# A change to a kernel

A Trainium2 kernel in Tile. Each change is traced through the code before it is run; then its result is given, and at the end why.

## The inputs

The reference program's inputs, by name, type and shape:

~~~text
L0_attn_a_x: float32 [4, 512, 128]
L0_attn_a_q_w: float32 [16, 64, 128]
L0_attn_a_q_b: float32 [16, 1, 64]
L0_attn_a_k_w: float32 [16, 64, 128]
L0_attn_a_k_b: float32 [16, 1, 64]
L0_attn_a_v_w: float32 [16, 64, 128]
L0_attn_a_v_b: float32 [16, 1, 64]
L0_attn_a_l_w: float32 [128, 1024]
L0_attn_a_l_b: float32 [1, 128]
L0_attn_b_w_attn: float32 [384, 128]
L0_attn_b_w_proj: float32 [128, 128]
L0_ffn_Wr: float32 [128, 16]
L0_ffn_Wg: float32 [16, 128, 64]
L0_ffn_Wu: float32 [16, 128, 64]
L0_ffn_Wd: float32 [16, 64, 128]
L0_ffn_Sg: float32 [128, 128]
L0_ffn_Su: float32 [128, 128]
L0_ffn_Sd: float32 [128, 128]
L1_attn_a_slope_rate: float32 [8, 1, 1]
L1_attn_a_qkvu_w: float32 [512, 128]
L1_attn_a_qkvu_b: float32 [512]
L1_attn_a_out_w: float32 [128, 128]
L1_attn_a_out_b: float32 [128]
L1_attn_a_theta: float32 [8, 1, 16]
L1_attn_b_w_norm_in: float32 [128]
L1_attn_b_w_norm_out: float32 [128]
L1_attn_b_router_w1: float32 [128, 64]
L1_attn_b_router_w2: float32 [64, 3]
L1_attn_b_router_b2: float32 [3]
L1_attn_b_ttt_w1: float32 [128, 32]
L1_attn_b_ttt_b1: float32 [32]
L1_attn_b_ttt_w2: float32 [32, 32]
L1_attn_b_ttt_b2: float32 [32]
L1_attn_b_lambdas: float32 [8]
L1_attn_b_slr_wq1: float32 [128, 32]
L1_attn_b_slr_wq2: float32 [128, 32]
L1_attn_b_slr_wk1: float32 [128, 32]
L1_attn_b_slr_wk2: float32 [128, 32]
L1_attn_b_slr_wv: float32 [128, 32]
L1_attn_b_slr_wo: float32 [32, 128]
L1_attn_b_slr_lam: float32 []
L1_attn_b_landmarks: float32 [64, 128]
L1_attn_b_mix_w: float32 [256, 128]
L1_attn_b_bus_compress: float32 [128, 128]
L1_attn_b_bus_expand: float32 [128, 128]
L1_attn_b_bus_publish: float32 [128, 128]
L1_ffn_W1: float32 [512, 128]
L1_ffn_b1: float32 [512]
L1_ffn_W2: float32 [128, 512]
L1_ffn_b2: float32 [128]
L2_attn_a_Wq: float32 [128, 128]
L2_attn_a_bq: float32 [128]
L2_attn_a_Wk: float32 [128, 128]
L2_attn_a_bk: float32 [128]
L2_attn_a_Wv: float32 [128, 128]
L2_attn_a_bv: float32 [128]
L2_attn_a_Wo: float32 [128, 128]
L2_attn_a_bo: float32 [128]
L2_attn_a_beta: float32 [1]
L2_attn_b_in_proj_w: float32 [512, 128]
L2_attn_b_conv_w: float32 [256, 4]
L2_attn_b_conv_b: float32 [256]
L2_attn_b_x_proj_w: float32 [96, 256]
L2_attn_b_dt_proj_w: float32 [256, 64]
L2_attn_b_dt_proj_b: float32 [256]
L2_attn_b_A_log: float32 [256, 16]
L2_attn_b_D: float32 [256]
L2_attn_b_out_proj_w: float32 [128, 256]
L2_ffn_gate_w: float32 [8, 128]
L2_ffn_gate_b: float32 [8]
L2_ffn_w1: float32 [8, 128, 176]
L2_ffn_b1: float32 [8, 176]
L2_ffn_w3: float32 [8, 128, 176]
L2_ffn_b3: float32 [8, 176]
L2_ffn_w2: float32 [8, 176, 128]
L2_ffn_b2: float32 [8, 128]
L2_ffn_sw1: float32 [128, 176]
L2_ffn_sb1: float32 [176]
L2_ffn_sw3: float32 [128, 176]
L2_ffn_sb3: float32 [176]
L2_ffn_sw2: float32 [176, 128]
L2_ffn_sb2: float32 [128]
L3_attn_a_qkv_w: float32 [128, 384]
L3_attn_a_qkv_b: float32 [384]
L3_attn_a_out_w: float32 [128, 128]
L3_attn_a_out_b: float32 [128]
L3_attn_b_in_proj_w: float32 [128, 512]
L3_attn_b_conv_w: float32 [256, 1, 4]
L3_attn_b_conv_b: float32 [256]
L3_attn_b_x_proj_w: float32 [256, 96]
L3_attn_b_dt_proj_w: float32 [64, 256]
L3_attn_b_dt_proj_b: float32 [256]
L3_attn_b_A_log: float32 [256, 16]
L3_attn_b_D_param: float32 [256]
L3_attn_b_out_proj_w: float32 [256, 128]
L3_ffn_wf: float32 [128, 128]
L3_ffn_uf: float32 [128, 128]
L3_ffn_bf: float32 [128]
L3_ffn_wi: float32 [128, 128]
L3_ffn_ui: float32 [128, 128]
L3_ffn_bi: float32 [128]
L3_ffn_wc: float32 [128, 128]
L3_ffn_uc: float32 [128, 128]
L3_ffn_bc: float32 [128]
L3_ffn_wo: float32 [128, 128]
L3_ffn_uo: float32 [128, 128]
L3_ffn_bo: float32 [128]
L3_ffn_in_c: float32 [128]
~~~

## The kernel

This version passes the check below. Parts that the changes do not touch are left out, as marked.

~~~python
from contextlib import ExitStack
import numpy as np
import concourse.bacc as bacc
import concourse.bass as bass
import concourse.tile as tile
from concourse import mybir
# ... lines 7 to 12 stand in the diff
PSUM = bass.MemoryType.PSUM
P = 128
B, S, D = 4, 512, 128
NT = B * S
NC = NT // P
CB = S // P
NEG = -1.0e30
FIRST = ("L0a", "L0f", "L0b")
SECOND = ("L1a", "L1f", "L1b")
LATE = ("L2a", "L2f", "L2b", "L3a", "L3f", "L3b")
class Pack:
    def __init__(self):
        self.groups = {}
        self.at = {}
# ... lines 27 to 34 left out
        self.at[name] = (group, off, a.shape)
    def row(self, name, a, part="rows"):
        a = np.asarray(a).reshape(-1)
        rows = self.rows[part]
        self.row_at[name] = (part, sum(x.size for x in rows), a.size)
        rows.append(a)
# ... lines 41 to 90 left out
    for n, at in (("q", 0), ("k", 128)):
# ... lines 92 to 98 left out
    for n, at in (("q", 0), ("k", 128)):
# ... lines 100 to 104 left out
    wide = np.arange(256)
    wide = np.where(wide % 32 < 16, wide // 32 * 16 + wide % 32, -1)
# ... lines 107 to 197 left out
class Plan:
    def __init__(self):
        self.todo = {}
    def at(self, n, f, *a):
        self.todo.setdefault(n, []).append((f, a))
    def run(self, n):
        for f, a in self.todo.pop(n, []):
            f(*a)
class Net:
    def __init__(self, ctx, tc, pk, dram):
        self.ctx, self.tc, self.nc, self.pk = ctx, tc, tc.nc, pk
        nc = self.nc
# ... lines 210 to 224 stand in the diff
        self.load(second, *SECOND)
        self.ident = cp.tile([P, P], F32, name="ident")
# ... lines 227 to 236 stand in the diff
            self.w[g] = pool.tile([P, a.shape[1]], F32, name="w_" + g)
            self.nc.sync.dma_start(self.w[g], a)
    def load_rows(self, pool, part):
        a = self.dram[part]
        self.rows[part] = pool.tile([P, a.shape[1]], F32, name=part)
        self.nc.sync.dma_start(self.rows[part], a.partition_broadcast(P))
    def load_late(self):
        if "L2a" not in self.w:
            late = self.ctx.enter_context(self.tc.tile_pool(name="late", bufs=1))
            self.load(late, *LATE)
            self.load_rows(late, "late")
    def W(self, name):
        g, off, (r, c) = self.pk.at[name]
        return self.w[g][:r, off : off + c]
    def row(self, name):
        part, off, n = self.pk.row_at[name]
        return self.rows[part][:, off : off + n]
    def mm(self, out, lhsT, rhs, start=True, stop=True, pin=False):
        i = self.nc.tensor.matmul(out, lhsT, rhs, start=start, stop=stop)
        if pin:
            self.tc.keep_in_program_order(i)
    def tr(self, out, in_, pin=True):
        i = self.nc.tensor.transpose(out, in_, self.ident)
# ... lines 260 to 297 stand in the diff
        iota = self.row("iota16")[:, :n].unsqueeze(1).to_broadcast(shape)
        cur = sp.tile(shape, F32, name="t2_cur")
        nc.vector.tensor_copy(cur, p)
        for _ in range(2):
            m = sp.tile([P, NC], F32, name="t2_m")
            c = sp.tile(shape, F32, name="t2_c")
            nc.vector.tensor_reduce(m, cur, AX.X, ALU.max)
            nc.vector.tensor_tensor(c, cur, m.unsqueeze(2).to_broadcast(shape), ALU.not_equal)
# ... lines 306 to 312 left out
    def softmax_tok(self, sp, logits, n):
        nc = self.nc
        shape = [P, NC, n]
# ... lines 316 to 322 left out
        nc.vector.reciprocal(z, z)
        nc.vector.tensor_tensor(e, e, z.unsqueeze(2).to_broadcast(shape), ALU.mult)
        return e
    def L0a(self):
        nc, tc = self.nc, self.tc
        LAG = 6
        with (
            tc.tile_pool(name="l0a_s", bufs=1) as sp,
# ... lines 331 to 337 stand in the diff
            v, q, k, z, es, vz, pc, ct = {}, {}, {}, {}, {}, {}, {}, {}
            def query(m):
                b, pr = divmod(m, 8)
                ps = pp.tile([P, S], F32, tag="mm", name="ps_q")
# ... lines 342 to 346 left out
                ps = pp.tile([P, S], F32, tag="mm", name="ps_k")
# ... lines 348 to 350 left out
            def value(b, c):
# ... lines 352 to 355 left out
                at = b * S + j * P
                ps = pp.tile([P, S], F32, tag="mm", name="ps_v")
                self.mm(ps, xT[:, at : at + P], vw[:, hs], pin=True)
                nc.vector.tensor_tensor(v[b][:, j, hs], ps, vb[:, hs], ALU.add)
            def scores(n):
# ... lines 361 to 370 left out
                for hh in range(2):
                    nc.scalar.activation(
# ... lines 373 to 375 left out
                        bias=mx[:, hh : hh + 1],
# ... lines 377 to 391 left out
                    pc[m] = pp.tile([P, S], F32, tag="ctx", name="ps_c")
# ... lines 393 to 407 left out
            def output(b, j):
                po = pp.tile([P, D], F32, tag="mm", name="ps_o")
                for pr in range(8):
                    self.mm(
                        po,
                        ct[8 * b + pr][:, j * P : j * P + P],
                        lw[:, pr * D : pr * D + D],
                        start=pr == 0,
                        stop=pr == 7,
                        pin=True,
# ... lines 418 to 429 stand in the diff
                for c in range(8):
                    plan.at(32 * (b - 1) + 4 * c + 2, value, b, c)
            for n in range(32 * B + LAG + 16):
                if n < 32 * B:
                    scores(n)
# ... lines 435 to 444 stand in the diff
        )
        sel = sp.tile([P, n, wide], F32, name="sel")
        nc.vector.tensor_copy(sel, quarter[:, :n].unsqueeze(2).to_broadcast([P, n, wide]))
        sel = sel.rearrange("p e f -> p (e f)")
        cw = sp.tile([P, NC, 4, 32], F32, name="cw")
        nc.gpsimd.memset(cw, 0.0)
        nc.gpsimd.memset(cw[:, :, :, n : n + 1], 1.0)
        cwT = sp.tile([P, NT], F32, name="cwT")
        hc, po = {}, {}
        plan = Plan()
        def turn(b):
            tok = cw[:, CB * b : CB * b + CB].rearrange("p c r q -> p c (r q)")
            self.transposed(pp, "u", cwT[:, b * S : b * S + S], tok, pin=True)
        def weigh(b, k):
            m = min(4, weighed - 4 * k)
            ps = pp.tile([P, 4, S], F32, tag="c", name="ps_c", bufs=1)
            for r in range(m):
                at = (4 * k + r) * P
                rs = slice(32 * r, 32 * r + 32)
# ... lines 464 to 468 left out
        def output(b, k):
            if k == 0:
                po[b] = pp.tile([P, CB, D], F32, tag="mm", name="ps_o")
            for j in (2 * k, 2 * k + 1):
                for m in range(NH):
                    r = last if m == NH - 1 else P
                    self.mm(
                        po[b][:, j],
                        hc[b][:r, m, j * P : j * P + P],
                        w2[:r, m * D : m * D + D],
                        start=m == 0,
                        stop=bias is None and m == NH - 1,
                        pin=True,
                    )
                if bias is not None:
                    at = b * S + j * P
                    self.mm(po[b][:, j], cwT[: n + 1, at : at + P], bias, start=False, pin=True)
            if k == 1:
                self.add_to_x(b, po[b])
        for b in range(B):
            for k in range((weighed + 3) // 4):
                at = max(NH * b + min(4 * k + 4, weighed), LAG + 2 * k)
                plan.at(at, weigh, b, k)
# ... lines 492 to 503 stand in the diff
                    turn(b)
            plan.run(m)
    def L0f(self):
        nc, tc = self.nc, self.tc
        with (
            tc.tile_pool(name="l0f_s", bufs=1) as sp,
# ... lines 510 to 516 stand in the diff
                for c in range(NC):
                    self.mm(pl[:, c], xT[:, c * P : c * P + P], self.W("f0_wr"), pin=True)
                pr = self.softmax_tok(sp, pl, 16)
                t2 = self.top2(sp, pr, pr, 16)
                nc.vector.tensor_copy(
                    cw[:, :, :, 0:16], t2.unsqueeze(2).to_broadcast([P, NC, 4, 16])
                )
            def hidden(b, m, hc):
                xb, cs = xT[:, b * S : b * S + S], slice(m * P, m * P + P)
                pg = pp.tile([P, S], F32, tag="mm", name="ps_g")
                self.mm(pg, wg[:, cs], xb, pin=True)
                pu = pp.tile([P, S], F32, tag="u", name="ps_u")
                self.mm(pu, wu[:, cs], xb, pin=True)
# ... lines 530 to 536 stand in the diff
        NK, DROP = 448, S - 391
# ... lines 538 to 552 stand in the diff
            tri = sp.tile([P, P], F32, name="tri")
# ... lines 554 to 571 left out
            ):
                imp = pi.tile([P, S], F32, name="imp")
                steps = [(b, g, j) for b in range(B) for g in range(4) for j in (3, 2, 1, 0)]
                def weights(n):
# ... lines 576 to 579 left out
                    for t in range(2):
# ... lines 581 to 597 left out
                        for u in range(2):
                            nc.scalar.activation(
# ... lines 600 to 602 left out
                                bias=mx[:, u : u + 1],
# ... lines 604 to 620 left out
                last = None
                for n in range(64):
# ... lines 623 to 625 left out
                    last = now
# ... lines 627 to 631 left out
            vt = [sp.tile([P, CB, 16, 32], F32, name=f"v{n}") for n in range(2)]
# ... lines 633 to 654 left out
            with (
                tc.tile_pool(name="l0b_p2", bufs=3, space=PSUM) as pp,
                tc.tile_pool(name="l0b_p3", bufs=1, space=PSUM) as po_,
            ):
# ... lines 659 to 680 left out
                    pt = po_.tile([P, CB, P], F32, tag="mm", name="ps_t")
# ... lines 682 to 686 left out
                    pv = po_.tile([P, CB, 16, 8], F32, tag="mm", name="ps_v")
# ... lines 688 to 723 left out
                def divide(n, ot):
                    b, g, _ = split(n)
                    if g == 0:
                        o[b] = rp.tile([P, CB, 16, 8], F32, tag="o", name="o", bufs=2)
                    pt = po_.tile([P, CB, 4, 32], F32, tag="mm", name="ps_ot")
# ... lines 729 to 740 left out
                def turn(n, b):
                    oT = rp.tile([P, S], F32, tag="oT", name="oT", bufs=2)
                    self.transposed(
                        po_, "mm", oT, o[b].rearrange("p j h d -> p j (h d)"), pin=True
                    )
                    plan.at(n + LAG + 4, project, b, oT)
                def project(b, oT):
                    px = po_.tile([P, CB, D], F32, tag="mm", name="ps_x")
# ... lines 749 to 773 left out
        with self.tc.tile_pool(name="l1a_t", bufs=2) as tp:
# ... lines 775 to 792 left out
    def L1a(self):
        nc, tc = self.nc, self.tc
# ... lines 795 to 801 stand in the diff
            nc.gpsimd.affine_select(
# ... lines 803 to 823 left out
            nc.vector.tensor_tensor(sl, sl, head.unsqueeze(1).to_broadcast([P, 2, 4]), ALU.mult)
            past = sp.tile([P, 2], F32, name="past")
            nc.vector.tensor_reduce(past, sl, AX.X, ALU.add)
            rp = es.enter_context(tc.tile_pool(name="l1a_r", bufs=2))
            vt = [sp.tile([P, CB, 8, 32], F32, name=f"v{n}") for n in range(2)]
            wt = [sp.tile([P, 2, CB, 4, 32], F32, name=f"w{n}") for n in range(2)]
            for t in vt + wt:
                nc.gpsimd.memset(t, 0.0)
            vb = self.row("a1_vb").rearrange("p (h d) -> p h d", h=8)
# ... lines 833 to 838 stand in the diff
                        self.mm(ps, self.W(f"a1_{n}w")[:, g * P : g * P + P], xT[:, bs], pin=True)
                        t = rp.tile([P, S], F32, tag=n, name="qk", bufs=4)
                        nc.scalar.activation(t, ps, AF.Silu, bias=self.W(f"a1_{n}b")[:, g : g + 1])
                        nc.gpsimd.tensor_tensor(t, t, trig[g], ALU.mult)
                        qk[n, g, b] = t
                ps = pp.tile([P, CB, 8, 16], F32, tag="mm", name="ps_v")
# ... lines 845 to 855 left out
                    ps = pp.tile([P, S], F32, tag="mm", name="ps_u")
# ... lines 857 to 860 left out
            def others(b):
# ... lines 862 to 864 left out
                    ps = pp.tile([P, CB, P], F32, tag="mm", name="ps_tb")
# ... lines 866 to 868 left out
                ps = pp.tile([P, 2, CB, 4, 16], F32, tag="mm", name="ps_st")
# ... lines 870 to 874 left out
                st = rp.tile([P, 2, CB, 4, 16], F32, name="st")
# ... lines 876 to 942 left out
            def output(b):
                pm = pp.tile([P, CB], F32, tag="mm", name="ps_m")
                for j in range(CB):
                    for g in range(2):
                        self.mm(
                            pm[:, j : j + 1],
                            sq[b][:, g, j * P : j * P + P],
                            self.ones[:, 0:1],
                            start=g == 0,
                            stop=g == 1,
                            pin=True,
                        )
                px = pp.tile([P, CB, D], F32, tag="mm", name="ps_x")
                for j in range(CB):
                    for g in range(2):
                        self.mm(
                            px[:, j],
                            gt[b][:, g, j * P : j * P + P],
                            self.W("a1_ow")[:, g * P : g * P + P],
                            start=g == 0,
                            stop=g == 1,
# ... lines 964 to 977 stand in the diff
                    others(b)
                    within(b)
                if b > 0:
                    output(b - 1)
# ... lines 982 to 985 left out
    def ternary(self):
# ... lines 987 to 991 left out
        ):
            for n in ("w1", "w2"):
# ... lines 994 to 997 left out
                ps = pp.tile([P, 1], F32, name="ps" + n)
# ... lines 999 to 1002 left out
                nc.vector.scalar_tensor_tensor(w, w, h, t, ALU.is_gt, ALU.subtract)
                self.quant[n] = w
    def L1f(self):
# ... lines 1006 to 1008 left out
        w1, w2 = self.quant["w1"], self.quant["w2"]
        with (
            tc.tile_pool(name="l1f_s", bufs=1) as sp,
# ... lines 1012 to 1019 stand in the diff
                    self.mm(ps, w1[:, m * P : m * P + P], xT[:, b * S : b * S + S])
                    nc.scalar.activation(h[:, m], ps, AF.Relu, bias=self.W("f1_b1")[:, m : m + 1])
                po = pp.tile([P, CB, D], F32, tag="o", name="ps_o")
                for j in range(CB):
                    for m in range(4):
                        self.mm(
                            po[:, j],
                            h[:, m, j * P : j * P + P],
                            w2[:, m * D : m * D + D],
# ... lines 1029 to 1035 stand in the diff
        m = sp.tile([r, 1], F32, name=name + "_m")
        z = sp.tile([r, 1], F32, name=name + "_z")
        nc.vector.tensor_reduce(m, ps, AX.X, ALU.max, negate=True)
        nc.vector.tensor_scalar(m, m, scale, None, ALU.mult)
        nc.scalar.activation(out, ps, AF.Exp, bias=m, scale=scale, accum_out=z)
        nc.vector.reciprocal(z, z)
# ... lines 1042 to 1060 stand in the diff
                )
# ... lines 1062 to 1104 left out
            for b in range(B):
                bs = slice(b * S, b * S + S)
# ... lines 1107 to 1111 left out
                    ps = pp.tile([64, S], F32, tag="mm", name="ps_qk")
# ... lines 1113 to 1138 left out
                    ps = pp.tile([P, CB, P], F32, tag="mm", name="ps_aT")
# ... lines 1140 to 1147 left out
                ps = pp.tile([P, S], F32, tag="mm", name="ps_slr")
# ... lines 1149 to 1154 left out
                ps = pp.tile([P, CB, D], F32, tag="mm", name="ps_o")
# ... lines 1156 to 1162 left out
                ms = rp.tile([P, CB], F32, name="ms")
# ... lines 1164 to 1170 stand in the diff
                    )
                ob = out[:, CB * b : CB * b + CB]
                nc.gpsimd.tensor_tensor(ob, y, x0[:, CB * b : CB * b + CB], ALU.add)
                ps = pp.tile([P, 1], F32, tag="sm", name="ps_mean")
                for j in range(CB):
                    self.mm(ps, ob[:, j], self.ones[:, 0:1], start=j == 0, stop=j == CB - 1)
# ... lines 1177 to 1183 left out
            for b in range(B):
                ctx = rp.tile([P, P], F32, name="ctx")
                nc.vector.tensor_copy(ctx, cur[:, b : b + 1].to_broadcast([P, P]))
                ps = pp.tile([P, D], F32, tag="sm", name="ps_be")
                self.mm(ps, ctx, self.W("b1_be"))
                ob = out[:, CB * b : CB * b + CB]
                xb = self.x[:, CB * b : CB * b + CB]
                nc.gpsimd.tensor_tensor(xb, xb, ob, ALU.add)
# ... lines 1192 to 1197 stand in the diff
            tc.tile_pool(name="l2a_s", bufs=1) as sp,
# ... lines 1199 to 1211 stand in the diff
                    ps = pp.tile([P, S], F32, tag="mm", name="ps_1")
                    self.mm(ps, self.W(f"a2_{n}w"), xb)
                    t = rp.tile([P, S], F32, tag="t", name="t")
                    nc.scalar.activation(t, ps, AF.Identity, bias=self.W(f"a2_{n}b"))
                    ps = pp.tile([P, S], F32, tag="mm2", name="ps_2")
                    self.mm(ps, self.W(f"a2_{n}ow"), xb)
                    nc.vector.scalar_tensor_tensor(
                        t, ps, self.W(f"a2_{n}ob"), t, ALU.add, ALU.subtract
# ... lines 1220 to 1223 left out
                ps = pp.tile([P, S], F32, tag="mm", name="ps_v")
# ... lines 1225 to 1244 left out
                nc.vector.reciprocal(den, den)
                nc.vector.tensor_tensor(num, num, den, ALU.mult)
# ... lines 1247 to 1253 stand in the diff
        with (
            tc.tile_pool(name="l2f_s", bufs=1) as sp,
# ... lines 1256 to 1262 stand in the diff
                pl = pp.tile([P, NC, 8], F32, tag="u", name="ps_l")
                for c in range(NC):
                    self.mm(pl[:, c], xT[:, c * P : c * P + P], self.W("f2_gw"), pin=True)
                pr = self.softmax_tok(sp, pl, 8)
                bi = sp.tile([P, NC, 8], F32, name="bi")
                gb = self.row("f2_gb").unsqueeze(1).to_broadcast([P, NC, 8])
                nc.vector.tensor_tensor(bi, pr, gb, ALU.add)
                t2 = self.top2(sp, bi, pr, 8)
                nc.vector.tensor_copy(cw[:, :, :, 0:8], t2.unsqueeze(2).to_broadcast([P, NC, 4, 8]))
            def hidden(b, m, hc):
                n = P if m < NH - 1 else 48
                xb, cs = xT[:, b * S : b * S + S], slice(m * P, m * P + n)
                p1 = pp.tile([P, S], F32, tag="mm", name="ps_1")
                self.mm(p1[:n], w1[:, cs], xb, pin=True)
                p3 = pp.tile([P, S], F32, tag="u", name="ps_3")
                self.mm(p3[:n], w3[:, cs], xb, pin=True)
                t = rp.tile([P, S], F32, name="t")
                nc.scalar.activation(t[:n], p1[:n], AF.Identity, bias=b1[:n, m : m + 1])
                nc.vector.scalar_tensor_tensor(
                    t[:n], p3[:n], b3[:n, m : m + 1], t[:n], ALU.add, ALU.mult
# ... lines 1283 to 1297 stand in the diff
            am = sp.tile([P, 32], F32, name="am")
# ... lines 1299 to 1301 left out
            nc.gpsimd.tensor_tensor(
                wc,
                w["in"][:, :256].unsqueeze(1).to_broadcast([P, 4, 256]),
                self.row(g + "_cw").rearrange("p (i c) -> p i c", i=4),
# ... lines 1306 to 1326 left out
            u, sz, dl, du, br, cr = {}, {}, {}, {}, {}, {}
            def bank(name):
# ... lines 1329 to 1334 stand in the diff
                    for i in (3, 2, 1, 0):
                        self.mm(
                            ps[:, 3 - i :],
                            wc[:, i, c * P : c * P + P],
                            xT[:, xb : xb + S - 3 + i],
# ... lines 1340 to 1349 left out
                for c in range(2):
                    ps = bank("ps_z")
                    self.mm(
                        ps,
                        w["in"][:, 256 + c * P : 256 + c * P + P],
                        xT[:, xb : xb + S],
# ... lines 1356 to 1358 left out
                    if c == 0:
                        yield
                u[b] = rp.tile([P, 2, S], F32, name="u")
# ... lines 1362 to 1367 stand in the diff
                cr[b] = rp.tile([P, S], F32, name="cr")
                def project(out, at, n):
                    ps = bank("ps_d")
                    for c in range(2):
                        self.mm(
                            ps[:n],
                            w["xp"][:, c * 320 + at : c * 320 + at + n],
# ... lines 1375 to 1382 left out
                dl[b] = rp.tile([P, 2, S], F32, name="dl")
                du[b] = rp.tile([P, 2, S], F32, name="du")
                e, w1, ln = (rp.tile([P, 2, S], F32, name=n, bufs=1) for n in ("e", "w1", "ln"))
                for c in range(2):
# ... lines 1387 to 1389 left out
                    nc.vector.tensor_scalar(dl[b][:, c], ps, db, 0.0, ALU.add, ALU.max)
                    nc.scalar.activation(e[:, c], ps, AF.Abs, bias=db)
# ... lines 1392 to 1404 stand in the diff
                project(cr[b], 192, P)
                yield
            plan = Plan()
# ... lines 1408 to 1418 left out
            def decay(n):
                b, c, i, h = place(n)
                da[n] = pp.tile([P, 2, S], F32, tag="dl", name="ps_dl", bufs=2)
                spread_over(da[n], dl, n)
                for t in range(2):
                    at = 16 * c + 4 * (2 * t + h) + i
                    nc.scalar.activation(
                        da[n][:, t], da[n][:, t], AF.Exp, scale=am[:, at : at + 1]
                    )
            def scan(n):
# ... lines 1429 to 1436 stand in the diff
                )
                for t in range(2):
                    nc.vector.tensor_tensor_scan(
# ... lines 1440 to 1446 stand in the diff
                b, c, i, _ = place(n)
# ... lines 1448 to 1462 left out
                if n % 8 == 6:
# ... lines 1464 to 1472 stand in the diff
                    for c in range(2):
                        self.mm(
                            ps[:, j],
                            y[b][:, c, j * P : j * P + P],
                            w["ow"][:, c * D : c * D + D],
                            start=c == 0,
                            stop=c == 1,
                            pin=True,
                        )
                self.add_to_x(b, ps)
            for _ in prepare(0):
                pass
            decay(0)
            for n in range(16 * B + 14):
                if n < 16 * B:
# ... lines 1488 to 1491 left out
                    if b + 1 < B:
# ... lines 1493 to 1502 stand in the diff
        nc, tc = self.nc, self.tc
# ... lines 1504 to 1510 stand in the diff
                out=tri,
# ... lines 1512 to 1518 left out
            tri8 = tri.unsqueeze(1).to_broadcast([P, 8, P])
# ... lines 1520 to 1534 left out
            vb = self.row("a3_vb").unsqueeze(1).to_broadcast([P, CB, D])
            bias = self.W("a3_b")
            one = self.ones[:, 0:1].to_broadcast([P, S])
# ... lines 1538 to 1543 stand in the diff
                    t = rp.tile([P, S], F32, tag=f"f{n}", name="f")
                    ex = rp.tile([P, S], F32, name="ex")
                    bn = bias[:, n : n + 1]
                    nc.scalar.activation(ex, ps, AF.Exp, bias=bn)
# ... lines 1548 to 1550 left out
                ps = pp.tile([P, CB, D], F32, tag="mm", name="ps_v")
# ... lines 1552 to 1565 left out
                ps = pp.tile([P, CB - 1, P], F32, tag="mm", name="ps_tb")
# ... lines 1567 to 1573 left out
                ps = pp.tile([P, CB - 1, P], F32, tag="mm", name="ps_st")
# ... lines 1575 to 1588 left out
            def within(b):
                for i in range(4):
                    sc = [pp.tile([P, 2, CB, P], F32, tag="sc", name="ps_s") for _ in range(2)]
                    for j in range(CB):
                        js = slice(j * P, j * P + P)
                        for r_ in range(4):
                            rs = slice(32 * r_, 32 * r_ + 32)
# ... lines 1596 to 1607 left out
            def sums(b):
                pn = pp.tile([P, S], F32, tag="n", name="ps_n", bufs=1)
                self.mm(pn, same, kc[b], pin=True)
                po = pp.tile([P, S], F32, tag="o", name="ps_o", bufs=1)
# ... lines 1612 to 1627 left out
                nc.vector.reciprocal(r[b], r[b])
                nc.vector.tensor_tensor(r[b], r[b], po, ALU.mult)
            def output(b):
# ... lines 1631 to 1637 stand in the diff
                    past(b)
                    within(b)
                if b > 0:
                    output(b - 1)
# ... lines 1642 to 1647 left out
    def L3f(self):
        nc, tc = self.nc, self.tc
        with (
            tc.tile_pool(name="l3f_s", bufs=1) as sp,
# ... lines 1652 to 1661 stand in the diff
                    ps = pp.tile([P, S], F32, tag="g" + n, name="ps_g")
                    self.mm(ps, self.W("f3_w" + n), xb, stop=False)
                    self.mm(ps, self.W("f3_u" + n), c, start=False)
                    gates[n] = rp.tile([P, S], F32, tag="g" + n, name="gate")
                    nc.scalar.activation(gates[n], ps, fn, bias=self.W("f3_b" + n))
                nc.vector.tensor_tensor(gates["f"], gates["f"], c, ALU.mult)
                nc.gpsimd.tensor_tensor(gates["i"], gates["i"], gates["c"], ALU.mult)
                nc.vector.tensor_tensor(c, gates["f"], gates["i"], ALU.add)
            bo = self.row("f3_bo").unsqueeze(1).to_broadcast([P, CB, D])
            for b in range(B):
                po = pp.tile([P, CB, D], F32, tag="mm", name="ps_o")
                for j in range(CB):
                    at = b * S + j * P
                    self.mm(po[:, j], xT[:, at : at + P], self.W("f3_wo"), stop=False)
                    self.mm(po[:, j], c[:, j * P : j * P + P], self.W("f3_uo"), start=False)
                h = rp.tile([P, CB, D], F32, name="h")
                nc.vector.tensor_tensor(h, po, bo, ALU.add)
# ... lines 1679 to 1684 stand in the diff
    "L2a", "L2f", "L2b", "L2f",
    "L3a", "L3f", "L3b", "L3f",
)
def kernel(**inputs):
# ... lines 1689 to 1691 left out
    dram = {
        n: nc.dram_tensor(n, a.shape, mybir.dt.from_np(a.dtype), kind="ExternalInput").ap()
        for n, a in arrays.items()
    }
# ... lines 1696 to 1702 stand in the diff
            if not s.startswith(("L0", "L1")):
                net.second.close()
            getattr(net, s)()
        o = out.rearrange("b (j p) d -> p (b j) d", p=P)
        net.first.close()
        net.second.close()
        for b in range(B):
            nc.sync.dma_start(o[:, CB * b : CB * b + CB], net.x[:, CB * b : CB * b + CB])
    r = run_bass_kernel_spmd(nc, [arrays], core_ids=[0])
    return r.results[0]["out"]
~~~

## The check

Each version is built for the chip and then run in the instruction-level simulator with its race detector on. The run must end, and the outputs must be finite and agree with the reference within bounds. A version can fail by a data race, a semaphore race, a deadlock, NaN or inf, wrong values, a read of memory that it has not written, or a refusal by the build. The simulator fills memory that was never written with NaN and refuses most reads of bytes that still belong to an earlier tile. Tile gives a tile its slot at its first write; tiles of one tag take their slots in the order in which the code first writes them, while other ready work may be reordered; a deadlock over slots is found when the kernel is built. The race detector takes semaphore waits and drains, with what follows from them, as order. Queue order serves between TensorE's matmuls and transposes, except in the row-tile case below; on another engine it does not order a compute instruction's write after an earlier compute instruction's read, whatever the distance. It also counts as data races, when nothing orders them, two engines on one PSUM bank and 32-partition quadrant, reads included; two matmuls from different row tiles of one tiling mode into one bank and quadrant; and two Pool instructions in which different Q7 cores both read or both write the same 16 partitions, the cores being counted from each operand's start partition. A wait on an engine's compute instruction covers its earlier compute instructions. Most reads of SBUF or PSUM bytes last written under another tensor's name are refused, padding included.

## Change 1, to the kernel above

~~~diff
--- before.py
+++ after.py
@@ -7,6 +7,7 @@
 from concourse.bass_utils import run_bass_kernel_spmd
 from concourse.masks import make_identity
 F32 = mybir.dt.float32
+I32 = mybir.dt.int32
 AF = mybir.ActivationFunctionType
 ALU = mybir.AluOpType
 AX = mybir.AxisListType
@@ -210,15 +211,18 @@
         cp = ctx.enter_context(tc.tile_pool(name="const", bufs=1))
         self.cp = cp
         self.x = cp.tile([P, NC, D], F32, name="x")
+        self.xn = cp.tile([P, NC, D], F32, name="xn")
+        self.ln = ctx.enter_context(tc.tile_pool(name="ln", bufs=2))
         x_in = dram["x"].rearrange("b (j p) d -> p (b j) d", p=P)
         for b in range(B):
             nc.sync.dma_start(self.x[:, CB * b : CB * b + CB], x_in[:, CB * b : CB * b + CB])
         self.w, self.dram = {}, dram
-        self.second, self.first = ExitStack(), ExitStack()
+        self.second, self.first, self.zeroth = ExitStack(), ExitStack(), ExitStack()
         second = self.second.enter_context(tc.tile_pool(name="second", bufs=1, side="right"))
         first = self.first.enter_context(tc.tile_pool(name="first", bufs=1, side="right"))
+        zeroth = self.zeroth.enter_context(tc.tile_pool(name="zeroth", bufs=1, side="right"))
         self.load(cp, "const")
-        self.load(first, *FIRST[:1])
+        self.load(zeroth, *FIRST[:1])
         self.rows = {}
         self.load_rows(cp, "rows")
         self.load(first, *FIRST[1:])
@@ -227,10 +231,9 @@
         make_identity(nc, self.ident)
         self.ones = cp.tile([P, P], F32, name="ones")
         nc.gpsimd.memset(self.ones, 1.0)
-        self.eps = {}
-        for n, v in (("1e-5", 1e-5), ("1e-6", 1e-6), ("f32", 1.1920929e-07)):
-            self.eps[n] = cp.tile([P, 1], F32, name="eps" + n.replace("-", "_"))
-            nc.gpsimd.memset(self.eps[n], v)
+        self.final = False
+        for b in range(B):
+            self.norm(b)
     def load(self, pool, *groups):
         for g in groups:
             a = self.dram["w_" + g]
@@ -260,38 +263,57 @@
         if pin:
             self.tc.keep_in_program_order(i)
     def rsqrt(self, out, in_, eps, scale=1.0):
-        self.nc.scalar.activation(out, in_, AF.Sqrt, bias=self.eps[eps], scale=scale)
-        self.nc.vector.reciprocal(out, out)
+        nc = self.nc
+        v, t = (self.ln.tile(list(out.shape), F32, tag=f"{n}{out.shape[1]}", name=n) for n in "vt")
+        nc.vector.tensor_scalar(v, in_, scale, eps, ALU.mult, ALU.add)
+        bits = out.bitcast(I32)
+        nc.vector.tensor_scalar(bits, v.bitcast(I32), 1, None, ALU.arith_shift_right)
+        nc.vector.tensor_scalar(bits, bits, -1.0, float(0x5F3759DF), ALU.mult, ALU.add)
+        for _ in range(4):
+            nc.vector.scalar_tensor_tensor(t, out, -0.5, out, ALU.mult, ALU.mult)
+            nc.vector.tensor_tensor(t, t, v, ALU.mult)
+            nc.vector.scalar_tensor_tensor(out, t, 1.5, out, ALU.add, ALU.mult)
     def transposed(self, pp, tag, outT, tok, pin=False):
         ps = pp.tile([P, CB, P], F32, tag=tag, name="ps_tr")
         for j in range(CB):
             self.tr(ps[:, j], tok[:, j], pin)
         self.nc.scalar.copy(outT, ps.rearrange("p j t -> p (j t)"))
-    def norm(self, sp, pp, keep=False):
+    def norm(self, b):
         nc = self.nc
-        xT = sp.tile([P, NT], F32, name="xT")
-        with self.tc.tile_pool(name="ln", bufs=1) as lp:
-            st = lp.tile([P, NC, 6], F32, name="ln_st")
-            mv = lp.tile([P, NC, 2], F32, name="ln_mv")
-            rs = lp.tile([P, NC], F32, name="ln_rs")
-            xn = (sp if keep else lp).tile([P, NC, D], F32, name="xn")
-            for c in range(NC):
-                nc.vector.bn_stats(st[:, c], self.x[:, c])
-                nc.vector.bn_aggr(mv[:, c], st[:, c])
-            self.rsqrt(rs, mv[:, :, 1], "1e-5")
-            for c in range(NC):
-                nc.vector.tensor_scalar(
-                    xn[:, c], self.x[:, c], mv[:, c, 0:1], rs[:, c : c + 1], ALU.subtract, ALU.mult
-                )
-            for b in range(B):
-                self.transposed(pp, "mm", xT[:, b * S : b * S + S], xn[:, CB * b : CB * b + CB])
-        return (xn, xT) if keep else xT
-    def add_to_x(self, b, ps, bias=None):
+        st = self.ln.tile([P, CB, 6], F32, name="ln_st")
+        mv = self.ln.tile([P, CB, 2], F32, name="ln_mv")
+        rs = self.ln.tile([P, CB], F32, name="ln_rs")
+        for j in range(CB):
+            nc.vector.bn_stats(st[:, j], self.x[:, CB * b + j])
+        for j in range(CB):
+            nc.vector.bn_aggr(mv[:, j], st[:, j])
+        self.rsqrt(rs, mv[:, :, 1], 1e-5)
+        for j in range(CB):
+            nc.vector.tensor_scalar(
+                self.xn[:, CB * b + j],
+                self.x[:, CB * b + j],
+                mv[:, j, 0:1],
+                rs[:, j : j + 1],
+                ALU.subtract,
+                ALU.mult,
+            )
+    def turn(self, pp, xT, b, tag="mm"):
+        self.transposed(
+            pp, tag, xT[:, b * S : b * S + S], self.xn[:, CB * b : CB * b + CB], pin=True
+        )
+    def add_bias(self, row):
+        for b in range(B):
+            xb = self.x[:, CB * b : CB * b + CB]
+            self.nc.gpsimd.tensor_tensor(
+                xb, xb, self.row(row).unsqueeze(1).to_broadcast([P, CB, D]), ALU.add
+            )
+    def add_to_x(self, b, ps):
         xb = self.x[:, CB * b : CB * b + CB]
         self.nc.vector.tensor_tensor(xb, xb, ps, ALU.add)
-        if bias is not None:
-            bb = self.row(bias).unsqueeze(1).to_broadcast([P, CB, D])
-            self.nc.gpsimd.tensor_tensor(xb, xb, bb, ALU.add)
+        self.done(b)
+    def done(self, b):
+        if not self.final:
+            self.norm(b)
     def top2(self, sp, p, probs, n):
         nc = self.nc
         shape = [P, NC, n]
@@ -331,7 +353,8 @@
             tc.tile_pool(name="l0a_r", bufs=3) as rp,
             tc.tile_pool(name="l0a_p", bufs=2, space=PSUM) as pp,
         ):
-            xT = self.norm(sp, pp)
+            xT = sp.tile([P, NT], F32, name="xT")
+            self.add_bias("a0_lb")
             qw, kw, vw, lw = (self.W("a0_" + n) for n in ("qw", "kw", "vw", "lw"))
             qb, kb, vb = self.W("a0_qb"), self.W("a0_kb"), self.row("a0_vb")
             plan = Plan()
@@ -418,12 +441,16 @@
                     )
                 xj = self.x[:, CB * b + j]
                 nc.vector.tensor_tensor(xj, xj, po, ALU.add)
-                nc.gpsimd.tensor_tensor(xj, xj, self.row("a0_lb"), ALU.add)
+                if j == CB - 1:
+                    self.done(b)
+            self.turn(pp, xT, 0)
             query(0)
             key(0)
             for c in range(8):
                 value(0, c)
             for m in range(1, 8 * B):
+                if m % 8 == 6 and m < 8 * B - 2:
+                    plan.at(4 * m - 25, self.turn, pp, xT, m // 8 + 1)
                 plan.at(4 * m - 4, query, m)
                 plan.at(4 * m - 3, key, m)
             for b in range(1, B):
@@ -435,10 +462,10 @@
                 if 0 <= n - LAG < 32 * B:
                     sums(n - LAG)
                 plan.run(n)
-    def experts(self, pools, NH, last, weighed, n, wide, gates, hidden, w2, bias=None):
+    def experts(self, pools, xT, NH, last, weighed, n, wide, gates, hidden, w2, bias=None):
         nc = self.nc
         sp, rp, pp = pools
-        LAG = 9
+        LAG = 12
         quarter = sp.tile([P, 32], F32, name="quarter")
         nc.vector.tensor_reduce(
             quarter, self.ident.rearrange("p (r q) -> p q r", r=4), AX.X, ALU.add
@@ -492,12 +519,15 @@
             at = max(at, NH * b + NH - 1) + 2
             plan.at(at, output, b, 0)
             plan.at(at + 1, output, b, 1)
-        gates(cw)
         for m in range(NH * B + 4):
             if m < NH * B:
                 b, k = divmod(m, NH)
                 if k == 0:
                     hc[b] = rp.tile([P, NH, S], F32, name="hc", bufs=2)
+                if m < B:
+                    self.turn(pp, xT, m)
+                if m == B:
+                    gates(cw)
                 hidden(b, k, hc[b])
             if m == LAG - 1:
                 for b in range(B):
@@ -510,7 +540,7 @@
             tc.tile_pool(name="l0f_r", bufs=3) as rp,
             tc.tile_pool(name="l0f_p", bufs=2, space=PSUM) as pp,
         ):
-            xT = self.norm(sp, pp)
+            xT = sp.tile([P, NT], F32, name="xT")
             wg, wu, wd = self.W("f0_Wg"), self.W("f0_Wu"), self.W("f0_Wd")
             def gates(cw):
                 pl = pp.tile([P, NC, 16], F32, tag="u", name="ps_l")
@@ -530,7 +560,7 @@
                 sg = rp.tile([P, S], F32, name="sg")
                 nc.scalar.activation(sg, pg, AF.Silu)
                 nc.vector.tensor_tensor(hc[:, m], sg, pu, ALU.mult)
-            self.experts((sp, rp, pp), 9, P, 8, 16, 64, gates, hidden, wd)
+            self.experts((sp, rp, pp), xT, 9, P, 8, 16, 64, gates, hidden, wd)
     def L0b(self):
         nc, tc = self.nc, self.tc
         SC = 8.0**-0.5
@@ -538,15 +568,18 @@
         with ExitStack() as es:
             sp = es.enter_context(tc.tile_pool(name="l0b_s", bufs=1))
             with tc.tile_pool(name="l0b_p0", bufs=2, space=PSUM) as pp:
-                xT = self.norm(sp, pp)
+                xT = sp.tile([P, NT], F32, name="xT")
                 q = [sp.tile([P, NT], F32, name=f"q{g}") for g in range(4)]
                 k = [sp.tile([P, NT], F32, name=f"k{g}") for g in range(4)]
                 for b in range(B):
                     bs = slice(b * S, b * S + S)
+                    self.turn(pp, xT, b)
                     for g in range(4):
                         for t, n, s in ((q, "q", SC), (k, "k", 1.0)):
                             ps = pp.tile([P, S], F32, tag="mm", name="ps_qk")
-                            self.mm(ps, self.W(f"b0_{n}w")[:, g * P : g * P + P], xT[:, bs])
+                            self.mm(
+                                ps, self.W(f"b0_{n}w")[:, g * P : g * P + P], xT[:, bs], pin=True
+                            )
                             nc.scalar.activation(
                                 t[g][:, bs], ps, AF.Identity, bias=self.W("aug_" + n), scale=s
                             )
@@ -795,7 +828,8 @@
         with ExitStack() as es:
             sp = es.enter_context(tc.tile_pool(name="l1a_s", bufs=1))
             pp = es.enter_context(tc.tile_pool(name="l1a_p", bufs=2, space=PSUM))
-            xT = self.norm(sp, pp)
+            xT = sp.tile([P, NT], F32, name="xT")
+            self.add_bias("a1_ob")
             trig = self.rotations(sp)
             tri = sp.tile([P, P], F32, name="tri1")
             nc.gpsimd.memset(tri, 1.0)
@@ -833,6 +867,7 @@
             qk, u, em, po, gt, sq = {}, {}, {}, {}, {}, {}
             def project(b):
                 bs = slice(b * S, b * S + S)
+                self.turn(pp, xT, b)
                 for n in ("k", "q"):
                     for g in range(2):
                         ps = pp.tile([P, S], F32, tag="mm", name="ps_qk")
@@ -964,14 +999,13 @@
                             pin=True,
                         )
                 rs = rp.tile([P, CB], F32, name="rs")
-                self.rsqrt(rs, pm, "1e-6", scale=1.0 / D)
+                self.rsqrt(rs, pm, 1e-6, scale=1.0 / D)
                 xb = self.x[:, CB * b : CB * b + CB]
                 for j in range(CB):
                     nc.vector.scalar_tensor_tensor(
                         xb[:, j], px[:, j], rs[:, j : j + 1], xb[:, j], ALU.mult, ALU.add
                     )
-                ob = self.row("a1_ob").unsqueeze(1).to_broadcast([P, CB, D])
-                nc.gpsimd.tensor_tensor(xb, xb, ob, ALU.add)
+                self.done(b)
             project(0)
             for b in range(B + 1):
                 if b < B:
@@ -1012,8 +1046,10 @@
             tc.tile_pool(name="l1f_r", bufs=2) as rp,
             tc.tile_pool(name="l1f_p", bufs=2, space=PSUM) as pp,
         ):
-            xT = self.norm(sp, pp)
+            xT = sp.tile([P, NT], F32, name="xT")
+            self.add_bias("f1_b2")
             for b in range(B):
+                self.turn(pp, xT, b)
                 h = rp.tile([P, 4, S], F32, name="h")
                 for m in range(4):
                     ps = pp.tile([P, S], F32, tag="mm", name="ps_h")
@@ -1029,7 +1065,7 @@
                             start=m == 0,
                             stop=m == 3,
                         )
-                self.add_to_x(b, po, "f1_b2")
+                self.add_to_x(b, po)
     def row_softmax(self, sp, out, ps, n, scale, name):
         nc = self.nc
         r = ps.shape[0]
@@ -1042,19 +1078,20 @@
         nc.vector.tensor_scalar(out, out, z, None, ALU.mult)
     def L1b(self):
         nc, tc = self.nc, self.tc
-        SC = 32.0**-0.5
+        SC, EPS = 32.0**-0.5, 1.1920929e-07
         with (
             tc.tile_pool(name="l1b_s", bufs=1) as sp,
             tc.tile_pool(name="l1b_r", bufs=2) as rp,
             tc.tile_pool(name="l1b_p", bufs=2, space=PSUM) as pp,
         ):
-            x0, xT = self.norm(sp, pp, keep=True)
+            xT = sp.tile([P, NT], F32, name="xT")
+            x0 = self.xn
             sq = sp.tile([P, NC, D], F32, name="sq")
             rs = sp.tile([P, NC], F32, name="rs")
             xr = sp.tile([P, NC, D], F32, name="xr")
             nc.gpsimd.tensor_tensor(sq, x0, x0, ALU.mult)
             nc.vector.tensor_reduce(rs, sq, AX.X, ALU.add)
-            self.rsqrt(rs, rs, "f32", scale=1.0 / D)
+            self.rsqrt(rs, rs, EPS, scale=1.0 / D)
             for c in range(NC):
                 nc.vector.scalar_tensor_tensor(
                     xr[:, c], x0[:, c], rs[:, c : c + 1], self.row("b1_wni"), ALU.mult, ALU.mult
@@ -1164,7 +1201,7 @@
                 nc.vector.tensor_copy(y, ps)
                 nc.gpsimd.tensor_tensor(y2, y, y, ALU.mult)
                 nc.vector.tensor_reduce(ms, y2, AX.X, ALU.add)
-                self.rsqrt(ms, ms, "f32", scale=1.0 / D)
+                self.rsqrt(ms, ms, EPS, scale=1.0 / D)
                 for j in range(CB):
                     nc.vector.scalar_tensor_tensor(
                         y[:, j], y[:, j], ms[:, j : j + 1], self.row("b1_wno"), ALU.mult, ALU.mult
@@ -1192,6 +1229,7 @@
                 nc.vector.scalar_tensor_tensor(
                     xb, ps.unsqueeze(1).to_broadcast([P, CB, D]), 0.1, xb, ALU.mult, ALU.add
                 )
+                self.done(b)
     def L2a(self):
         nc, tc = self.nc, self.tc
         with (
@@ -1199,13 +1237,15 @@
             tc.tile_pool(name="l2a_r", bufs=2) as rp,
             tc.tile_pool(name="l2a_p", bufs=2, space=PSUM) as pp,
         ):
-            xT = self.norm(sp, pp)
+            xT = sp.tile([P, NT], F32, name="xT")
+            self.add_bias("a2_ob")
             be = sp.tile([P, 1], F32, name="be")
             nbe = sp.tile([P, 1], F32, name="nbe")
             nc.scalar.activation(be, self.row("a2_beta"), AF.Exp)
             nc.vector.tensor_scalar(nbe, be, -1.0, None, ALU.mult)
             one = self.ones[:, 0:1].to_broadcast([P, S])
             for b in range(B):
+                self.turn(pp, xT, b)
                 xb = xT[:, b * S : b * S + S]
                 pq = {}
                 for n in ("q", "k"):
@@ -1247,7 +1287,7 @@
                 po = pp.tile([P, CB, D], F32, tag="o", name="ps_o")
                 for j in range(CB):
                     self.mm(po[:, j], num[:, j * P : j * P + P], self.W("a2_ow"))
-                self.add_to_x(b, po, "a2_ob")
+                self.add_to_x(b, po)
     def L2f(self):
         nc, tc = self.nc, self.tc
         NH = 13
@@ -1256,7 +1296,7 @@
             tc.tile_pool(name="l2f_r", bufs=3) as rp,
             tc.tile_pool(name="l2f_p", bufs=2, space=PSUM) as pp,
         ):
-            xT = self.norm(sp, pp)
+            xT = sp.tile([P, NT], F32, name="xT")
             w1, w3, w2 = self.W("f2_w1"), self.W("f2_w3"), self.W("f2_w2")
             b1, b3 = self.W("f2_b1"), self.W("f2_b3")
             def gates(cw):
@@ -1283,15 +1323,14 @@
                 )
                 nc.scalar.activation(hc[:n, m], t[:n], AF.Silu)
             self.experts(
-                (sp, rp, pp), NH, 48, 11, 8, 176, gates, hidden, w2, self.W("f2_b2")
+                (sp, rp, pp), xT, NH, 48, 11, 8, 176, gates, hidden, w2, self.W("f2_b2")
             )
     def mamba(self, g):
         nc, tc = self.nc, self.tc
         LAG = 4
         with ExitStack() as es:
             sp = es.enter_context(tc.tile_pool(name=g + "_s", bufs=1))
-            with tc.tile_pool(name=g + "_n", bufs=2, space=PSUM) as pp:
-                xT = self.norm(sp, pp)
+            xT = sp.tile([P, NT], F32, name="xT")
             rp = es.enter_context(tc.tile_pool(name=g + "_r", bufs=2))
             pp = es.enter_context(tc.tile_pool(name=g + "_p", bufs=1, space=PSUM))
             w = {n: self.W(f"{g}_{n}") for n in ("in", "cb", "xp", "dw", "db", "al", "d", "ow")}
@@ -1329,6 +1368,9 @@
                 return pp.tile([P, S], F32, tag="mm", name=name)
             def prepare(b):
                 xb = b * S
+                self.turn(pp, xT, b)
+                yield
+                eng = nc.vector if b == 0 else nc.gpsimd
                 raw = rp.tile([P, 2, 2, S], F32, name="raw", bufs=1)
                 for c in range(2):
                     ps = bank("ps_x")
@@ -1362,6 +1404,7 @@
                 sz[b] = rp.tile([P, 2, S], F32, name="sz")
                 nc.scalar.activation(u[b], raw[:, 0], AF.Silu)
                 nc.scalar.activation(sz[b], raw[:, 1], AF.Silu)
+                yield
                 yield
                 xd = rp.tile([64, S], F32, name="xd", bufs=1)
                 br[b] = rp.tile([P, S], F32, name="br")
@@ -1392,13 +1435,13 @@
                     if c == 0:
                         yield
                 nc.scalar.activation(e, e, AF.Exp, scale=-1.0)
-                nc.gpsimd.tensor_scalar(w1, e, 1.0, None, ALU.add)
+                eng.tensor_scalar(w1, e, 1.0, None, ALU.add)
                 nc.scalar.activation(ln, w1, AF.Ln)
-                nc.gpsimd.tensor_scalar(w1, w1, 1.0, None, ALU.subtract)
-                nc.gpsimd.tensor_tensor(w1, w1, e, ALU.subtract)
-                nc.gpsimd.tensor_tensor(ln, ln, w1, ALU.subtract)
-                nc.gpsimd.tensor_tensor(dl[b], dl[b], ln, ALU.add)
-                nc.gpsimd.tensor_tensor(du[b], dl[b], u[b], ALU.mult)
+                eng.tensor_scalar(w1, w1, 1.0, None, ALU.subtract)
+                eng.tensor_tensor(w1, w1, e, ALU.subtract)
+                eng.tensor_tensor(ln, ln, w1, ALU.subtract)
+                eng.tensor_tensor(dl[b], dl[b], ln, ALU.add)
+                eng.tensor_tensor(du[b], dl[b], u[b], ALU.mult)
                 yield
                 project(br[b], 64, P)
                 yield
@@ -1429,8 +1472,6 @@
                 b = n // 16
                 ps = pp.tile([P, 2, S], F32, tag="du", name="ps_du")
                 spread_over(ps, du, n)
-                if n + 1 < 16 * B:
-                    decay(n + 1)
                 ht = rp.tile([P, 2, S], F32, name="ht", bufs=3)
                 nc.vector.tensor_tensor(
                     ht, ps, br[b].unsqueeze(1).to_broadcast([P, 2, S]), ALU.mult
@@ -1440,7 +1481,7 @@
                         ht[:, t], da[n][:, t], ht[:, t], 0.0, ALU.mult, ALU.add
                     )
                 hc[n] = rp.tile([P, 2, S], F32, name="hc", bufs=6)
-                nc.gpsimd.tensor_tensor(
+                (nc.vector if n == 16 * B - 1 else nc.gpsimd).tensor_tensor(
                     hc[n], ht, cr[b].unsqueeze(1).to_broadcast([P, 2, S]), ALU.mult
                 )
             def read(n):
@@ -1464,9 +1505,11 @@
                     nc.vector.scalar_tensor_tensor(
                         y[b][:, c], u[b][:, c], w["d"][:, c : c + 1], yp[c], ALU.mult, ALU.add
                     )
-                    nc.gpsimd.tensor_tensor(y[b][:, c], y[b][:, c], sz[b][:, c], ALU.mult)
+                    (nc.vector if n == 16 * B - 2 else nc.gpsimd).tensor_tensor(
+                        y[b][:, c], y[b][:, c], sz[b][:, c], ALU.mult
+                    )
                     if c == 1:
-                        plan.at(16 * b + 16 + 13, output, b)
+                        plan.at(16 * b + 16 + 13 if b + 1 < B else n + LAG + 2, output, b)
             def output(b):
                 ps = bank("ps_o").rearrange("p (j d) -> p j d", j=CB)
                 for j in range(CB):
@@ -1493,10 +1536,9 @@
                         next(ahead, None)
                 if n % 2 == 1 and 0 <= n - 1 - LAG < 16 * B:
                     read(n - 1 - LAG)
-                if n == 16 * B + LAG + 2:
-                    output(B - 1)
-                elif n < 16 * B:
-                    plan.run(n)
+                if n + 1 < 16 * B:
+                    decay(n + 1)
+                plan.run(n)
     def L2b(self):
         self.mamba("L2b")
     def L3a(self):
@@ -1504,7 +1546,8 @@
         with ExitStack() as es:
             sp = es.enter_context(tc.tile_pool(name="l3a_s", bufs=1))
             pp = es.enter_context(tc.tile_pool(name="l3a_p", bufs=2, space=PSUM))
-            xT = self.norm(sp, pp)
+            xT = sp.tile([P, NT], F32, name="xT")
+            self.add_bias("a3_ob")
             tri = sp.tile([P, P], F32, name="tri3")
             nc.gpsimd.memset(tri, 1.0)
             nc.gpsimd.affine_select(
@@ -1538,6 +1581,7 @@
             q, k, v, km, em, wt, kc, r = {}, {}, {}, {}, {}, {}, {}, {}
             def project(b):
                 bs = slice(b * S, b * S + S)
+                self.turn(pp, xT, b)
                 for n, to in ((1, k), (0, q)):
                     ps = pp.tile([P, S], F32, tag="mm", name="ps_f")
                     self.mm(ps, self.W("a3_w")[:, n * P : n * P + P], xT[:, bs], pin=True)
@@ -1631,7 +1675,7 @@
                 ps = pp.tile([P, CB, D], F32, tag="mm", name="ps_o")
                 for j in range(CB):
                     self.mm(ps[:, j], r[b][:, j * P : j * P + P], self.W("a3_ow"), pin=True)
-                self.add_to_x(b, ps, "a3_ob")
+                self.add_to_x(b, ps)
             project(0)
             for b in range(B + 1):
                 if b < B:
@@ -1652,10 +1696,11 @@
             tc.tile_pool(name="l3f_r", bufs=2) as rp,
             tc.tile_pool(name="l3f_p", bufs=2, space=PSUM) as pp,
         ):
-            xT = self.norm(sp, pp)
+            xT = sp.tile([P, NT], F32, name="xT")
             c = sp.tile([P, S], F32, name="c")
             nc.vector.tensor_copy(c, self.W("f3_in_c").to_broadcast([P, S]))
             for b in range(B):
+                self.turn(pp, xT, b)
                 xb = xT[:, b * S : b * S + S]
                 gates = {}
                 for n, fn in (("f", AF.Sigmoid), ("i", AF.Sigmoid), ("c", AF.Tanh)):
@@ -1679,6 +1724,7 @@
                 nc.scalar.activation(h, h, AF.Tanh)
                 xb = self.x[:, CB * b : CB * b + CB]
                 nc.vector.tensor_tensor(xb, xb, h, ALU.add)
+                self.done(b)
 STAGES = (
     "L0a", "L0f", "L0b", "L0f",
     "L1a", "L1f", "L1b", "L1f",
@@ -1696,7 +1742,10 @@
     out = nc.dram_tensor("out", (B, S, D), F32, kind="ExternalOutput").ap()
     with tile.TileContext(nc) as tc, ExitStack() as ctx:
         net = Net(ctx, tc, pk, dram)
-        for s in STAGES:
+        for n, s in enumerate(STAGES):
+            net.final = n == len(STAGES) - 1
+            if n > 0:
+                net.zeroth.close()
             if not s.startswith("L0"):
                 net.first.close()
                 net.load_late()
~~~

### Trace

1. The diff, hunk by hunk.
   - Imports gain `I32`.
   - `Net.__init__`: adds `xn` [P,16,128] fp32 (8192 B per partition), pool `ln` (bufs=2) and right-side pool `zeroth` for L0a's weights. `self.eps` goes, `final` comes, and `norm(b)` runs four times.
   - `rsqrt`: a bit-level seed with four Newton steps on VectorE, tags v4/t4/v16/t16.
   - `norm`, `turn`, `add_bias`, `add_to_x`, `done`: normalisation moves to each stage's tail. The transpose goes to `turn`, one PSUM bank of tag "mm".
   - L0a: `xT`, `add_bias`, `done(b)` at the last j, `turn` for b=0 directly and for the others through the plan.
   - `experts`: LAG 12, `turn` at m<B, `gates` at m==B. L0f and L2f pass `xT`.
   - L0b, L1a, L1f, L2a, L3a, L3f: `turn` per b. L1b: `x0 = self.xn`.
   - mamba: `turn` inside `prepare`, extra yields, engine swaps, moved `decay` and `output`.
   - Main loop: `final`, `zeroth.close()`.

2. Is the new `rsqrt` legal and correct? `v = in*scale + eps`. The seed is `bits = -(v>>1) + 0x5F3759DF`, the multiply and add computed in fp32. VectorE integers in such fp32 arithmetic are exact only below 2^24, so the low bits round by tens of units, harmless in a seed. Then `t = -0.5*y*y`, `t *= v`, `y = (t+1.5)*y`, which is Newton's step. Its one possible PSUM operand, `pm`, is the only tensor input of its instruction. `out` is written through `bits` before it is read. This holds.

3. Does moving the bias alter the values? The order per stage is: `xn` from the previous tail, then `add_bias` on `x`, then the stage's contribution, then `done(b)`, which normalises the sum. The block input `xn` was taken before the bias, as before. The sums match.

4. Pool nesting on the right side: second, first, zeroth opened; zeroth closed at n=1, first at L1a, second at L2a. That is last in, first out. The groups after `FIRST[:1]` sit in `first`, and L0a runs only at n=0. Nothing reads a closed group in the printed lines.

5. L0a: who writes each quarter of `xT` before its first read? The old `self.norm` filled all 2048 columns. Now `self.turn(pp, xT, 0)` writes columns 0..511. The others come from `if m % 8 == 6 and m < 8 * B - 2:` with `plan.at(4 * m - 25, self.turn, pp, xT, m // 8 + 1)`. With B=4 the bound is 30, so m = 6, 14, 22:
   - m=22: key 88-25 = 63, b=3, columns 1536..2047.
   - m=14: key 56-25 = 31, b=2, columns 1024..1535.
   - m=6: key 24-25 = -1, b=1, columns 512..1023.

6. Is key -1 ever run? `Plan.at` stores under the exact key, and `Plan.run` pops only the exact n: `for f, a in self.todo.pop(n, [])`. The driving loop is `for n in range(32 * B + LAG + 16)`, with n from 0 to 149, ending in `plan.run(n)`. No printed line calls `plan.run(-1)`, and the lines between set-up and loop are all visible. The entry for b=1 stays in the dictionary.

7. Who reads that quarter? `value` for b=1 is planned at `32 * (b - 1) + 4 * c + 2`, so c=0 runs at n=2. It does `self.mm(ps, xT[:, at : at + P], vw[:, hs], pin=True)` with `at = b * S + j * P`, which is at least 512. `query(8)` follows at n=28. For b=2 the reads begin at n=34, after the turn at 31; for b=3 at n=66, after 63. The pattern confirms that b=1's turn belonged before n=2. `xT` is a fresh tile with no other printed writer, so columns 512..1023 are unwritten at n=2 on every schedule.

8. `experts`: LAG=12, L0f NH=9, weighed 8. `weigh(0,0)` is at 12, after the local `turn` at m=11; `weigh(0,1)` is at 14. `output(0,*)` is at 16 and 17, before `hc[2]` takes its slot at m=18. The last `output` is at 38, below 40. L2f: last at 54, below 56. `gates` at m=4 follows the turns at 0..3. It closes.

9. L1b: `xT` is allocated with no printed `turn`. Its uses are in left-out lines, which may refill it from `xr`; nothing can be concluded. `done(b)` overwrites `xn` only in the second loop, after `ob` has read `x0` for every b.

10. mamba: `turn` takes a [P,4,128] tile of tag "mm", 2048 B, the same as `bank`'s. Its ScalarE copy frees it before the next bank. `output(3)` is planned for n+LAG+2 with n=62, so 68, inside `range(16 * B + 14)` = 78. `decay(n+1)` now follows `scan(n)` and still precedes `scan(n+1)`. No fault shows.

11. Weighing. The lost turn is certain and sits in the first stage, ahead of anything doubtful such as L1b. The TensorE read at n=2 takes SBUF bytes that were never written. The simulator holds NaN there, so NaN in the outputs is the nearest other label, but the cause met first is the unwritten read. The forecast is a failure as a read of memory never written.

Verdict before the run: it reads memory that it has not written, or goes out of bounds (chance of passing: 3 in 100).

### Result

The version read memory that it had not written, or went out of bounds.

~~~text
RuntimeError: Attempt to read data for sbuf tensor xT_236 (id: 38) accessed memory that's uninitialized
~~~

## Trying a fix

Steps 5 to 7 found this. The message's xT_236 fits L0a's `xT`: `4 * m - 25` is -1 at m=6, so b=1's turn never runs before `value(1, 0)` reads at n=2. The repair must supply a key of 0 or 1; other printed plan keys are nonnegative.

~~~diff
--- before.py
+++ after.py
@@ -451,5 +451,5 @@
             for m in range(1, 8 * B):
                 if m % 8 == 6 and m < 8 * B - 2:
-                    plan.at(4 * m - 25, self.turn, pp, xT, m // 8 + 1)
+                    plan.at(max(4 * m - 25, 0), self.turn, pp, xT, m // 8 + 1)
                 plan.at(4 * m - 4, query, m)
                 plan.at(4 * m - 3, key, m)
~~~

The b=1 turn now runs at n=0, behind `query(1)`, and fills columns 512..1023 before the first read at n=2; keys 31 and 63 stay. It takes one more bank of tag "mm", whose ScalarE copy frees it, in program order with the other pinned work. The remaining risk is a fault hidden behind the first: `L1b` has no printed turn, and its left-out lines likely fill `xT` from `xr`. That risk is modest. Chance of passing: 86 in 100.

The patched version passed the check.

The pass confirms that the missing turn was the fault and settles the doubt over `L1b` for the check; the patched version was not run on a chip. The try's "must supply a key of 0 or 1" is too narrow: key 2 would serve, its turn being stored before `value(1, 0)`, as would a direct call. That left-out lines fill `xT` in `L1b` stays a guess. The patch cures the fault, keeps the whole change and adds no wait beyond the missing transpose's own.

## Why change 1 failed

The deciding rule comes from the code: `Plan.run` pops only the exact key, so work stored outside the loop's range is dropped in silence. Before the change `self.norm` filled all of `xT` before any matmul read it. On a chip (not run) nothing would raise the error, but batch 1's projections would be computed from leftover SBUF bytes, so the code itself shows harm.

The trace in hindsight. Step 6 decided it, and step 7 then found the read. Recounted, the keys and first reads of steps 5 to 7, the expert slots 12, 14, 16, 17, 38 and 54, and mamba's 68 below 78 all stand. Step 9 met left-out lines for L1b's `xT` and drew no conclusion about it. No second fault was named.

To carry over. When a whole-tile producer is split into pieces scheduled by a formula, compute every piece's slot, the first above all: check that it lies inside the range the driving loop runs and before the first reader of that piece.
